# A change to a kernel

A Trainium2 kernel in Tile for eight cores. Each change is traced through the code before it is run; then its result is given, and at the end why.

## The inputs

From the reference program:

~~~python
kernel_name = 'mk_adj_resnorm_d1_adj_r2_33b9d9'
_drawn_inputs = setup_float32
def setup_float32(seed: int=0):
    np.random.seed(seed)
    _w = jnp.asarray
    def _rec_inputs():
        import jax
        import jax.numpy as jnp
        _gk = jax.random.key(0)
        x = -0.0001538 + 1 * jax.random.normal(jax.random.fold_in(_gk, 1), (16, 512, 384), jnp.float32)
        _a = jax.random.bernoulli(jax.random.fold_in(_gk, 2), 0.03125, (16, 512, 512))
        _a = jnp.logical_or(_a, jnp.swapaxes(_a, -1, -2))
        _a = jnp.logical_or(_a, jnp.eye(512, dtype=bool))
        _af = _a.astype(jnp.float32)
        _af = _af * jax.random.uniform(jax.random.fold_in(_gk, 3), (16, 512, 512), jnp.float32, 0.05, 4.42607)
        adj = _af
        return (x, adj)
    x, adj = _rec_inputs()
    def _L0_gnn_setup():
        import jax, jax.numpy as jnp
        import numpy as np
        NUM_HEADS = 12
        HIDDEN = 384
        HEAD = HIDDEN // NUM_HEADS
        SCALE = HIDDEN ** (-0.5)
        key = jax.random.key(0)
        ks = jax.random.split(key, 8)
        B, N = (16, 256)
        std = HIDDEN ** (-0.5)
        return {'x': jax.random.normal(ks[0], (B, N, HIDDEN), dtype=jnp.float32), 'encoding_bias': jax.random.normal(ks[1], (B, N, N), dtype=jnp.float32), 'Wq': jax.random.normal(ks[2], (HIDDEN, HIDDEN), dtype=jnp.float32) * std, 'Wk': jax.random.normal(ks[3], (HIDDEN, HIDDEN), dtype=jnp.float32) * std, 'Wv': jax.random.normal(ks[4], (HIDDEN, HIDDEN), dtype=jnp.float32) * std, 'bv': jax.random.normal(ks[5], (HIDDEN,), dtype=jnp.float32) * 0.01, 'Wo': jax.random.normal(ks[6], (HIDDEN, HIDDEN), dtype=jnp.float32) * std, 'bo': jax.random.normal(ks[7], (HIDDEN,), dtype=jnp.float32) * 0.01}
    _L0_gnn_all = _L0_gnn_setup()
    _L0_gnn_in = {k: v for k, v in _L0_gnn_all.items() if k in ('Wq', 'Wk', 'Wv', 'bv', 'Wo', 'bo')}
    del _L0_gnn_all
    return {'x': x, 'adj': adj, 'L0_gnn_Wq': _L0_gnn_in['Wq'], 'L0_gnn_Wk': _L0_gnn_in['Wk'], 'L0_gnn_Wv': _L0_gnn_in['Wv'], 'L0_gnn_bv': _L0_gnn_in['bv'], 'L0_gnn_Wo': _L0_gnn_in['Wo'], 'L0_gnn_bo': _L0_gnn_in['bo']}
def setup_float32(seed=0):
    import zlib
    import numpy as np
    out = dict(_drawn_inputs(seed))
    spreads = {}
    factors = {'L0_gnn_bv': 5.148, 'L0_gnn_bo': 5.682}
    for name, (base, spread) in spreads.items():
        noise = np.random.default_rng([zlib.crc32(name.encode()), seed]).standard_normal(out[name].shape)
        drawn = base * np.exp(spread * noise) if base else spread * noise
        out[name] = jnp.asarray(drawn.astype(out[name].dtype))
    for name, factor in factors.items():
        out[name] = (out[name] * factor).astype(out[name].dtype)
    return out
def setup_inputs():
    return {k: jnp.asarray(v).astype(jnp.bfloat16) for k, v in setup_float32(0).items()}
~~~

## The kernel

This version passes the check below.

~~~python
from contextlib import ExitStack
from concourse import mybir
import concourse.bass as bass
from concourse.kernels.custom_comms.mesh import tile_mesh_allgather_device
from concourse.masks import make_identity
F32 = mybir.dt.float32
BF = mybir.dt.bfloat16
AF = mybir.ActivationFunctionType
ALU = mybir.AluOpType
ET = mybir.EngineType
NB, N, C, H, D = 2, 512, 384, 12, 32
NT = N // 128
SCALE = float(C) ** -0.5
EPS = 1e-5
PBUFS = 20
RDY = dict(w0=4000, x0a=2850, x0b=3750, a00=4900, a01=6400, w12=8200, wv=9700, x1=11300, a1=13400, wo=14650, xb=6250, end=14650)
NBUSY = 1
ORDER = """
xt00:Q wqk0:P xt01:P wqk0.e:D xt01.e:D xt00.e:A E00.e:A q00a:Q k00a:Q q00a.e:D k00a.e:A k00b:Q k00b.e:D s0:P
E01.e:A xb:G q00b:P am0:D x0:A k01:P q00b.e:D s1:P x1:A x2:A x3:A k01.e:D q01:P q01.e:D q02:P s2:P q02.e:D
v11:P k02:P x4:A m0:G m1:D v11.e:D s3:P v03:P k02.e:D x5:A x6:A m2:D v02:P v03.e:D x7:A v02.e:D s4:P m3:G v01:P
m6:D m5:G x8:A v01.e:D x9:A v00:P s5:P m7:D q10:P q11:Q m8:D v00.e:D x11:A enter:G x10:A q10.e:D m9:G k10:P
s6:P v12:P q11.e:D k10.e:D E10.e:A m4:D pv0:P m11:G m10:D x12:A v12.e:D x13:A pv2:P s7:P x14:A pv4:P x15:A
pv1:P m13:D r00:D n00:D pv3:P m14:D s8:P pv5:P x16:A r10:D n10:D v13:P v13.e:D s9:P m12:G x17:A ob1:P k12:P
am1:D ob0:Q x18:A ob1.e:D q12:Q m15:G x19:A ob0.e:D k12.e:D E11.e:A y0:P s10:P yc0:A m19:D q12.e:D y1:P ck0:D
bn0:D pv6:P x20:A yc1:A m16:D ba0:D pv7:P s11:P m20:D m17:G x21:A m18:G bn1:D x22:A k11:P rs0:G ap0:D pv8:P
ba1:D snd0:G s12:P m21:D r20:D x23:A k11.e:D rs1:G x24:A x25:A n20:D s13:P ap1:D m22:D x26:A m23:D ob2:P pv9:P
pv10:P ob2.e:D m24:D pv11:P s14:P x27:A r30:D n30:D y2:P x28:A x29:A v10:P m27:D yc2:D snd1:G m25:G v10.e:D
s15:P x30:A m26:G bn2:D ob3:P pv12:P ob3.e:D y3:P x31:A yc3:A ba2:D rs2:G m28:D m29:D s16:P x32:A ap2:D pv13:P
bn3:D pv14:P ba3:D x33:A s17:P r40:D snd2:G rs3:G x34:A m31:D n40:D ap3:D ob4:P snd3:G m30:D s18:P x35:A x36:A
pv15:P m32:G ob4.e:D y4:P s19:P m33:D m34:D m36:G m35:D yc4:D x37:A x38:A pv16:P bn4:D x39:A pv17:P r50:D ba4:D
n50:D rs4:G m37:D s20:P ob5:P x40:A ob5.e:D y5:P m38:D s21:P x41:A yc5:A ap4:G pv18:P m39:D w0:P pv19:P m40:D
bn5:D snd4:G ba5:D ck1:D m41:D x42:A x43:A ck2:D s22:P x44:A ck3:D x45:A pv20:P rs5:G s23:P ap5:D snd5:G m42:D
r60:D n60:D ob6:P x46:A x47:A m43:G m44:D m45:D pv21:Q pv22:P cl0:D ob6.e:D cl1:D y6:Q cl2:D r70:D n70:D m47:D
m46:G yc6:A oa7:P pv23:Q oa7.e:D bn6:D y17:Q r72:D ba6:D n72:D cl3:D cl4:D ob7:P ob7.e:D cz0:D rs6:A ap6:D y7:P
snd6:G cz1:D bn7:D ba7:D cz2:D cz3:D ce7:D cz4:D rs7:A ap7:D snd7:G
""".split()
def input_shard_spec():
    s = ("core_a", "core_b", "hbm")
    return {"x": (s, None, None), "adj": (s, None, None)}
def kernel(tc, ins, outs):
    nc = tc.nc
    x, adj, out = ins["x"], ins["adj"], outs[0]
    Wq, Wk, Wv, Wo = (ins["L0_gnn_" + n] for n in ("Wq", "Wk", "Wv", "Wo"))
    bv, bo = ins["L0_gnn_bv"], ins["L0_gnn_bo"]
    with (
        tc.sbuf_pool(name="cst", bufs=1) as cst,
        tc.sbuf_pool(name="pp", bufs=PBUFS) as ppool,
        tc.sbuf_pool(name="wk", bufs=3) as wk,
        tc.psum_pool(name="psS", bufs=3) as psS,
        tc.psum_pool(name="psM", bufs=2) as psM,
    ):
        x_sb = [cst.tile([128, NT, C], BF, name=f"x{b}") for b in range(NB)]
        aT = [cst.tile([128, NT, N], BF, name=f"aT{b}") for b in range(NB)]
        wqk_sb = cst.tile([128, 2, C], BF, name="wqk")
        xT = [cst.tile([128, 3, N], BF, name=f"xT{b}") for b in range(NB)]
        wqkT0 = cst.tile([128, 2, 3, 128], BF, name="wqkT0")
        wqkT12 = cst.tile([128, 2, 3, 256], BF, name="wqkT12")
        wvT = cst.tile([128, 3, C], BF, name="wvT")
        woT = cst.tile([128, 3, C], BF, name="woT")
        qT = [[cst.tile([128, N], BF, name=f"qT{b}{g}") for g in range(3)] for b in range(NB)]
        kT = [[cst.tile([128, N], BF, name=f"kT{b}{g}") for g in range(3)] for b in range(NB)]
        E = [[cst.tile([128, 2, NT, 128], BF, name=f"E{b}{i}") for i in range(2)] for b in range(NB)]
        V = [[cst.tile([128, H, D + 1], BF, name=f"V{b}{m}") for m in range(NT)] for b in range(NB)]
        osb = [[cst.tile([128, C], BF, name=f"o{b}{t}") for t in range(NT)] for b in range(NB)]
        CW = [C] * 7 + [C + 2]
        res = [cst.tile([128, CW[u]], BF, name=f"res{u}") for u in range(8)]
        recv = [cst.tile([128, 8, CW[u]], BF, name=f"recv{u}") for u in range(8)]
        rall = cst.tile([128, 96], F32, name="rall")
        chk = cst.tile([128, 96], F32, name="chk")
        cnt = cst.tile([128, 4], F32, name="cnt")
        amn = cst.tile([128, NT * N], BF, name="amn")
        amin_f = cst.tile([128, 2], F32, name="amin_f")
        esum = cst.tile([128, 4], F32, name="esum")
        flag = cst.tile([1, 1], mybir.dt.int32, name="flag")
        ones = cst.tile([128, 1], BF, name="ones")
        bvb = cst.tile([128, C], BF, name="bvb")
        bo_p = cst.tile([128, C], BF, name="bo_p")
        row0 = cst.tile([128, 128], BF, name="row0")
        bob = cst.tile([128, C], BF, name="bob")
        xb = cst.tile([128, NT, C], BF, name="xb")
        ident = cst.tile([128, 128], BF, name="ident")
        epsb = cst.tile([128, 1], F32, name="epsb")
        mhalf = cst.tile([128, 1], F32, name="mhalf")
        nc.gpsimd.memset(bo_p[:], 0.0)
        xr = lambda b, t0, t1: x[b, t0 * 128 : t1 * 128].rearrange("(t p) c -> p t c", p=128)
        tr = nc.sync.dma_start_transpose
        nc.scalar.dma_start(out=wqk_sb[:, 0], in_=Wq[0:128])
        nc.scalar.dma_start(out=wqk_sb[:, 1], in_=Wk[0:128])
        nc.scalar.dma_start(out=bvb[:], in_=bv[None, :].to_broadcast([128, C]))
        nc.scalar.dma_start(out=bob[:], in_=bo[None, :].to_broadcast([128, C]))
        nc.sync.dma_start(out=x_sb[0][:, 0:2], in_=xr(0, 0, 2))
        nc.sync.dma_start(out=x_sb[0][:, 2:4], in_=xr(0, 2, 4))
        for h in range(2):
            tr(out=aT[0][:, :, h * 256 : h * 256 + 256], in_=adj[0, h * 256 : h * 256 + 256])
        tr(out=wqkT12[:, 0], in_=Wq[128:C])
        tr(out=wqkT12[:, 1], in_=Wk[128:C])
        tr(out=wvT[:], in_=Wv[:, :])
        tr(out=xT[1][:], in_=x[1])
        tr(out=aT[1][:], in_=adj[1])
        tr(out=woT[:], in_=Wo[:, :])
        nc.sync.dma_start(out=x_sb[1][:], in_=xr(1, 0, 4))
        nc.sync.dma_start(out=bo_p[0:1, :], in_=bo[None, :])
        make_identity(nc, ident[:])
        for b in range(NB):
            for m in range(NT):
                nc.gpsimd.memset(V[b][m][:, :, D : D + 1], 1.0)
        nc.gpsimd.memset(row0[:], 0.0)
        nc.gpsimd.memset(row0[0:1, :], 1.0)
        nc.gpsimd.memset(epsb[:], EPS)
        nc.gpsimd.memset(mhalf[:], -0.5)
        nc.gpsimd.memset(ones[:], 1.0)
        nc.gpsimd.memset(res[7][:, C:], 0.0)
        nc.scalar.preload_act_table_set("natural_log_exp_and_others")
        EV = {"DVE": nc.vector.tensor_copy, "ACT": lambda out, in_: nc.scalar.activation(out=out, in_=in_, func=AF.Copy), "POOL": nc.gpsimd.tensor_copy}
        ELT = {"DVE": nc.vector, "POOL": nc.gpsimd}
        T = {}
        steps = {}
        def add(name, fn):
            steps[name] = fn
        def mtile(key, w, dt, e):
            k = 2 if dt == BF else 1
            ps = psS.tile([128, 1024 * k], dt, name="S", tag="S") if e == "PES" else psM.tile([128, 512 * k], dt, name="m", tag="m")
            T[key] = ps[:, 0:w]
            return T[key]
        def transposes(name, blocks, dst, deps, ready=0, a=None):
            n = len(blocks)
            def pe(e):
                ps = mtile(name, n * 128, BF, e)
                for i, blk in enumerate(blocks):
                    nc.tensor.transpose(ps[:, i * 128 : (i + 1) * 128], blk, ident[:])
            def ev(e):
                s = T.pop(name)
                EV[e](out=dst, in_=s if a is None else s.rearrange("p (a n) -> p a n", a=a))
            add(name, pe)
            engs = {"DVE": 70 + int(0.52 * 128 * n), "ACT": 180 + int(0.7 * 128 * n)}
            add(name + ".e", ev)
        def wqkT(g, i, ct):
            return wqkT12[:, i, ct, (g - 1) * 128 : g * 128] if g else wqkT0[:, i, ct, :]
        def proj(b, g, i, half=None):
            dst = (qT, kT)[i][b][g]
            name = f"{'qk'[i]}{b}{g}" + ("" if half is None else "ab"[half])
            cols = slice(0, N) if half is None else slice(half * 256, half * 256 + 256)
            w = cols.stop - cols.start
            def pe(e):
                ps = mtile(name, w, F32, e)
                for ct in range(3):
                    nc.tensor.matmul(ps[:], lhsT=wqkT(g, i, ct), rhs=xT[b][:, ct, cols], start=(ct == 0), stop=(ct == 2))
            def ev(e):
                EV[e](out=dst[:, cols], in_=T.pop(name))
            xs_ = [] if b else [f"xt0{h}.e" for h in range(2) if half is None or h == half]
            add(name, pe)
            add(name + ".e", ev)
        def vproj(b, m):
            name = f"v{b}{m}"
            def pe(e):
                ps = mtile(name, C, F32, e)
                for ct in range(3):
                    nc.tensor.matmul(ps[:], lhsT=xT[b][:, ct, m * 128 : (m + 1) * 128], rhs=wvT[:, ct, :], start=(ct == 0), stop=(ct == 2))
            def ev(e):
                nc.vector.tensor_tensor(
                    out=V[b][m][:, :, 0:D],
                    in0=T.pop(name).rearrange("p (h d) -> p h d", h=H),
                    in1=bvb[:].rearrange("p (h d) -> p h d", h=H),
                    op=ALU.add,
                )
            add(name, pe)
            add(name + ".e", ev)
        def emake(b, i, ready):
            name = f"E{b}{i}"
            def ev(e):
                nc.scalar.activation(
                    out=E[b][i][:], in_=aT[b][:, :, i * 256 : i * 256 + 256].rearrange("p m (t n) -> p t m n", t=2),
                    func=AF.Exp, accum_out=esum[:, 2 * b + i : 2 * b + i + 1],
                )
            add(f"{name}.e", ev)
        seq = [(b, t, g) for b in range(NB) for ts in (([0, 1], [2], [3]) if b == 0 else ([0], [1], [2], [3])) for g in range(3) for t in ts]
        NS = len(seq)
        slot = {s: k for k, s in enumerate(seq)}
        def attention(k):
            b, t, g = seq[k]
            def sc(e):
                S = [psS.tile([128, 2, NT, 128], F32, name="S", tag="S") for _ in range(2)]
                for m in range(NT):
                    for j in range(4):
                        r = slice(32 * j, 32 * j + 32)
                        nc.tensor.matmul(
                            S[j // 2][:, j % 2, m, :],
                            lhsT=kT[b][g][r, m * 128 : (m + 1) * 128],
                            rhs=qT[b][g][r, t * 128 : (t + 1) * 128],
                            start=True, stop=True, tile_position=(32 * j, 0),
                        )
                T["S", k] = S
            add(f"s{k}", sc)
            for s in range(2):
                def ex(e, s=s):
                    p = ppool.tile([128, 2, NT * 128], BF, name="p", tag="p")
                    nc.scalar.activation(out=p[:].rearrange("p a n -> p (a n)"), in_=T["S", k][s][:].rearrange("p a m n -> p (a m n)"), func=AF.Exp, scale=SCALE)
                    T["P", k, s] = p
                def mu(e, s=s):
                    p = T["P", k, s]
                    ELT[e].tensor_tensor(
                        out=p[:], in0=p[:],
                        in1=E[b][t // 2][:, t % 2].rearrange("p m n -> p (m n)")[:, None, :].to_broadcast([128, 2, NT * 128]),
                        op=ALU.mult,
                    )
                i = 2 * k + s
                add(f"x{i}", ex)
                add(f"m{i}", mu)
        def weighted(b, t, gs):
            u, n = b * NT + t, len(gs)
            ks = [slot[b, t, g] for g in gs]
            key = f"{u}{gs[0]}"
            rl = rall[:, u * H + gs[0] * 4 : u * H + (gs[0] + n) * 4][:, :, None]
            def pv(e, i):
                if i == 0:
                    T["O", key] = mtile(("O", key), n * 4 * (D + 1), F32, e).rearrange("p (h d) -> p h d", d=D + 1)
                O = T["O", key]
                for j in range(4):
                    p = T["P", ks[i], j // 2]
                    for m in range(NT):
                        nc.tensor.matmul(O[:, 4 * i + j, :], lhsT=p[:, j % 2, m * 128 : (m + 1) * 128], rhs=V[b][m][:, 4 * gs[i] + j, :], start=(m == 0), stop=(m == NT - 1))
            def recip(e):
                nc.vector.reciprocal(out=rl, in_=T["O", key][:, :, D : D + 1])
            def norm(e):
                nc.vector.tensor_tensor(
                    out=osb[b][t][:, gs[0] * 128 : (gs[0] + n) * 128].rearrange("p (h d) -> p h d", d=D),
                    in0=T.pop(("O", key))[:, :, 0:D], in1=rl.to_broadcast([128, 4 * n, D]), op=ALU.mult,
                )
            for i, k in enumerate(ks):
                deps = [f"m{2 * k}", f"m{2 * k + 1}"] + ([f"pv{ks[i - 1]}"] if i else [f"v{b}{m}.e" for m in range(NT)])
                add(f"pv{k}", lambda e, i=i: pv(e, i))
            add(f"r{key}", recip)
            add(f"n{key}", norm)
        def finish(b, t):
            u = b * NT + t
            last = u == 2 * NT - 1
            ks = [slot[b, t, g] for g in range(3)]
            oT = cst.tile([128, 3, 128], BF, name=f"oT{u}")
            y_sb = cst.tile([128, C], F32, name=f"y{u}")
            rs = wk.tile([128, 1], F32, name="rs", tag=f"rs{u}")
            mv = wk.tile([128, 2], F32, name="mv", tag=f"mv{u}")
            ob = lambda g: osb[b][t][:, g * 128 : (g + 1) * 128]
            for gs in ([0, 1], [2]) if last else ([0, 1, 2],):
                weighted(b, t, gs)
            if last:
                transposes(f"oa{u}", [ob(0), ob(1)], oT[:, 0:2, :].rearrange("p a n -> p (a n)"), [f"n{u}0"])
                transposes(f"ob{u}", [ob(2)], oT[:, 2, :], [f"n{u}2"])
            else:
                transposes(f"ob{u}", [ob(0), ob(1), ob(2)], oT[:].rearrange("p a n -> p (a n)"), [f"n{u}0"])
            def y1(e):
                y = mtile(("y", u), C, F32, e)
                nc.tensor.matmul(y[:], lhsT=ident[:], rhs=(xb if b == 0 else x_sb[b])[:, t, :], start=True, stop=False)
                if b:
                    nc.tensor.matmul(y[:], lhsT=row0[:], rhs=bo_p[:], start=False, stop=False)
                for ct in range(2):
                    nc.tensor.matmul(y[:], lhsT=oT[:, ct, :], rhs=woT[:, ct, :], start=False, stop=False)
                if not last:
                    y2(e)
            def y2(e):
                nc.tensor.matmul(T["y", u][:], lhsT=oT[:, 2, :], rhs=woT[:, 2, :], start=False, stop=True)
            wo = [] if b else ["xb"]
            if last:
                add(f"y1{u}", y1)
                add(f"y{u}", y2)
                yt = f"y1{u}"
            else:
                add(f"y{u}", y1)
                yt = f"y{u}"
            st = wk.tile([128, 6], F32, name="st", tag=f"st{u}")
            def bn(e):
                nc.vector.bn_stats(out=st[:], in_=(T["y", u] if last else y_sb)[:])
            def ba(e):
                nc.vector.bn_aggr(out=mv[:], in_=st[:])
            def yc(e):
                EV[e](out=y_sb[:], in_=T["y", u][:])
            def rstd(e):
                if e == "ACT":
                    nc.scalar.activation(out=rs[:], in_=mv[:, 1:2], func=AF.Ln, bias=epsb[:])
                    nc.scalar.activation(out=rs[:], in_=rs[:], func=AF.Exp, scale=-0.5)
                    return
                nc.gpsimd.tensor_scalar(out=rs[:], in0=mv[:, 1:2], scalar1=EPS, scalar2=None, op0=ALU.add)
                nc.gpsimd.tensor_tensor(out=rs[:], in0=rs[:], in1=mhalf[:], op=ALU.pow)
            def center(e):
                nc.vector.tensor_scalar(out=y_sb[:], in0=T["y", u], scalar1=mv[:, 0:1], scalar2=None, op0=ALU.subtract)
            def apply(e):
                if last:
                    nc.vector.tensor_scalar(out=res[u][:, 0:C], in0=y_sb[:], scalar1=rs[:], scalar2=None, op0=ALU.mult)
                else:
                    ELT[e].tensor_scalar(out=res[u][:, 0:C], in0=y_sb[:], scalar1=mv[:, 0:1], scalar2=rs[:], op0=ALU.subtract, op1=ALU.mult)
            def send(e):
                parts = [(slice(0, 64), u), (slice(64, 128), u + 1)] if last else [(slice(0, 128), u)]
                inc = [cc.remote_dma_broadcast_einops(recv[u][p], res[u][p], remote_sem=cc.sems[i], repeat="R p f -> S p R f") for p, i in parts]
                for n, (p, i) in zip(inc, parts):
                    cc.wait_inc(cc.sems[i], n, acquire=[recv[u][p]])
                    nc.sync.dma_start(out=out.rearrange("(r b) (t p) c -> b t p r c", b=NB, p=128)[b, t, p], in_=recv[u][p, :, 0:C])
            add(f"bn{u}", bn)
            add(f"ba{u}", ba)
            if last:
                add(f"rs{u}", rstd)
                add(f"ce{u}", center)
                add(f"ap{u}", apply)
            else:
                add(f"yc{u}", yc)
                add(f"rs{u}", rstd)
                add(f"ap{u}", apply)
            add(f"snd{u}", send)
        def xb_add(e):
            ELT[e].tensor_tensor(out=xb[:], in0=x_sb[0][:], in1=bob[:][:, None, :].to_broadcast([128, NT, C]), op=ALU.add)
        add("xb", xb_add)
        def amin(b):
            def low(e):
                src = aT[b][:].rearrange("p m n -> p (m n)")
                nc.vector.tensor_scalar(out=amn[:], in0=src, scalar1=0.0, scalar2=3e38, op0=ALU.add, op1=ALU.min, accum_out=amin_f[:, b : b + 1])
            add(f"am{b}", low)
        def chain(name, deps, ops):
            for i, (f, d) in enumerate(ops):
                add(f"{name}{i}", f)
            return f"{name}{len(ops) - 1}"
        def in_range(k0, k1, count):
            r, ck = rall[:, k0:k1], chk[:, k0:k1]
            V_, d = nc.vector, 70 + (k1 - k0)
            return [
                (lambda e: V_.tensor_scalar(out=ck, in0=r, scalar1=1.0 / N - 2e-6, scalar2=None, op0=ALU.is_lt), d),
                (lambda e: V_.scalar_tensor_tensor(out=ck, in0=r, scalar=1.0 / N + 2e-6, in1=ck, op0=ALU.is_gt, op1=ALU.add), d),
                (lambda e: V_.scalar_tensor_tensor(out=ck, in0=r, scalar=1e-30, in1=ck, op0=ALU.is_ge, op1=ALU.mult), d),
                (lambda e: V_.scalar_tensor_tensor(out=ck, in0=r, scalar=1e5, in1=ck, op0=ALU.is_le, op1=ALU.mult, accum_out=count), d + 70),
            ]
        def checks():
            V_, X = nc.vector, mybir.AxisListType.X
            c = lambda i: cnt[:, i : i + 1]
            e_ok = chain("ck", ["am0", "am1"] + [f"E{b}{i}.e" for b in range(NB) for i in range(2)], [
                (lambda e: V_.tensor_reduce(out=c(2), in_=amin_f[:], axis=X, op=ALU.min), 70),
                (lambda e: V_.tensor_reduce(out=c(3), in_=esum[:], axis=X, op=ALU.add), 70),
                (lambda e: V_.tensor_scalar(out=c(3), in0=c(3), scalar1=1e25, scalar2=None, op0=ALU.is_le), 70),
                (lambda e: V_.scalar_tensor_tensor(out=c(2), in0=c(2), scalar=-57.0, in1=c(3), op0=ALU.is_ge, op1=ALU.mult), 70),
            ])
            early = chain("cl", [e_ok] + [f"r{u}0" for u in range(6)], in_range(0, 72, c(0)) + [(lambda e: V_.tensor_tensor(out=c(0), in0=c(0), in1=c(2), op=ALU.mult), 70)])
            return chain("cz", [early, "r60", "r70", "r72"], in_range(72, 96, c(1)) + [
                (lambda e: V_.tensor_scalar(out=res[7][:, C : C + 1], in0=c(1), scalar1=c(0), scalar2=95.5, op0=ALU.add, op1=ALU.is_lt), 80),
            ])
        def warm(e):
            ps = mtile("warm", 512, F32, e)
            for i in range(5):
                nc.tensor.matmul(ps[:], lhsT=wz[:, 0:128], rhs=wz[:], start=True, stop=True)
        def busy(e):
            ps = mtile("busy", 512, F32, e)
            for i in range(2):
                nc.tensor.matmul(ps[:], lhsT=wz[:, 0:128], rhs=wz[:], start=True, stop=True)
        for i in range(NBUSY):
            add(f"w{i}", busy)
        wz = cst.tile([128, 512], BF, name="wz")
        nc.vector.memset(wz[:], 0.0)
        xblk = lambda b, h: [x_sb[b][:, t, ct * 128 : (ct + 1) * 128] for ct in range(3) for t in (2 * h, 2 * h + 1)]
        for h, rdy in ((0, RDY["x0a"]), (1, RDY["x0b"])):
            transposes(f"xt0{h}", xblk(0, h), xT[0][:, :, h * 256 : h * 256 + 256], [], rdy, a=3)
        wblk = [wqk_sb[:, k, ct * 128 : (ct + 1) * 128] for k in range(2) for ct in range(3)]
        transposes("wqk0", wblk, wqkT0[:].rearrange("p a c d -> p (a c d)"), [], RDY["w0"])
        add("enter", lambda e: None)
        for b in range(NB):
            for g in range(3):
                for i in (1, 0):
                    for half in (0, 1) if b == g == 0 else (None,):
                        proj(b, g, i, half)
            for i in range(2):
                emake(b, i, RDY["a1" if b else f"a0{i}"])
            for m in range(NT):
                vproj(b, m)
        for k in range(NS):
            attention(k)
        for b in range(NB):
            amin(b)
            for t in range(NT):
                finish(b, t)
        checks()
        mine = nc.dram_tensor("mine", [NB, N, C], BF)
        every = nc.dram_tensor("every", [8 * NB, N, C], BF)
        def guarded():
            a_f = cst.tile([128, N], F32, name="a_f")
            e_b = cst.tile([128, N], BF, name="e_b")
            eT = cst.tile([128, NT, 128], BF, name="eT")
            sm = cst.tile([128, 8], F32, name="sm")
            qs = cst.tile([128, 128], BF, name="qs")
            ks = cst.tile([128, N], BF, name="ks")
            vs = cst.tile([128, NT, 128], BF, name="vs")
            og = cst.tile([128, 128], BF, name="og")
            xt = cst.tile([128, C], BF, name="xt")
            flat = lambda u: recv[u][:].rearrange("p r c -> p (r c)")[:, 0 : 3 * N]
            qf, kf = (flat(u).rearrange("p (g n) -> p g n", g=3) for u in (0, 1))
            vf = flat(2).rearrange("p (m c) -> p m c", m=NT)
            oT_all = flat(3)
            xi, y_b = x_sb[0], res[0]
            ai = cst.tile([128, NT, N], BF, name="ai")
            with tc.For_i(0, NB) as bb:
                nc.sync.dma_start(out=xi[:], in_=x[bass.ds(bb, 1)].rearrange("o (t p) c -> p (o t) c", p=128))
                nc.sync.dma_start(out=ai[:], in_=adj[bass.ds(bb, 1)].rearrange("o (t p) c -> p (o t) c", p=128))
                for h in range(2):
                    ps = psM.tile([128, 6, 128], BF, name="gx", tag="m")
                    for i in range(6):
                        nc.tensor.transpose(ps[:, i, :], xi[:, 2 * h + i % 2, (i // 2) * 128 : (i // 2 + 1) * 128], ident[:])
                    nc.vector.tensor_copy(out=xT[0][:, :, h * 256 : h * 256 + 256], in_=ps[:].rearrange("p (a t) n -> p a (t n)", a=3))
                for g in range(3):
                    for i, dst in ((0, qf), (1, kf)):
                        ps = psM.tile([128, N], F32, name="gq", tag="m")
                        for ct in range(3):
                            nc.tensor.matmul(ps[:], lhsT=wqkT(g, i, ct), rhs=xT[0][:, ct, :], start=(ct == 0), stop=(ct == 2))
                        nc.vector.tensor_copy(out=dst[:, g, :], in_=ps[:])
                for m in range(NT):
                    ps = psM.tile([128, C], F32, name="gv", tag="m")
                    for ct in range(3):
                        nc.tensor.matmul(ps[:], lhsT=xT[0][:, ct, m * 128 : (m + 1) * 128], rhs=wvT[:, ct, :], start=(ct == 0), stop=(ct == 2))
                    nc.vector.tensor_tensor(out=vf[:, m, :], in0=ps[:], in1=bvb[:], op=ALU.add)
                with tc.For_i(0, NT * 3) as tg:
                    tt, gg = tg // 3, tg % 3
                    nc.vector.tensor_copy(out=qs[:], in_=qf[:, bass.ds(gg, 1), bass.ds(tt * 128, 128)].rearrange("p o n -> p (o n)"))
                    nc.vector.tensor_copy(out=ks[:], in_=kf[:, bass.ds(gg, 1), :].rearrange("p o n -> p (o n)"))
                    nc.vector.tensor_copy(out=vs[:], in_=vf[:, :, bass.ds(gg * 128, 128)])
                    for j in range(4):
                        r = slice(32 * j, 32 * j + 32)
                        S = psM.tile([128, N], F32, name="gs", tag="m")
                        nc.tensor.matmul(S[:], lhsT=qs[r, :], rhs=ks[r, :], start=True, stop=True, tile_position=(32 * j, 0))
                        nc.vector.scalar_tensor_tensor(out=a_f[:], in0=S[:], scalar=SCALE, in1=ai[:, bass.ds(tt, 1), :].rearrange("p o n -> p (o n)"), op0=ALU.mult, op1=ALU.add)
                        nc.vector.tensor_reduce(out=sm[:, 0:1], in_=a_f[:], axis=mybir.AxisListType.X, op=ALU.max)
                        nc.vector.tensor_reduce(out=sm[:, 1:2], in_=a_f[:], axis=mybir.AxisListType.X, op=ALU.min)
                        nc.vector.tensor_tensor(out=sm[:, 2:3], in0=sm[:, 0:1], in1=sm[:, 1:2], op=ALU.subtract)
                        nc.vector.tensor_tensor(out=sm[:, 2:3], in0=sm[:, 2:3], in1=sm[:, 0:1], op=ALU.logical_or)
                        nc.vector.tensor_scalar(out=sm[:, 3:4], in0=sm[:, 0:1], scalar1=-3e38, scalar2=-1.0, op0=ALU.max, op1=ALU.mult)
                        nc.scalar.activation(out=e_b[:], in_=a_f[:], func=AF.Exp, bias=sm[:, 3:4], accum_out=sm[:, 4:5])
                        nc.vector.tensor_scalar(out=sm[:, 4:5], in0=sm[:, 4:5], scalar1=1e-30, scalar2=None, op0=ALU.max)
                        nc.vector.reciprocal(out=sm[:, 5:6], in_=sm[:, 4:5])
                        nc.vector.tensor_tensor(out=sm[:, 5:6], in0=sm[:, 5:6], in1=sm[:, 2:3], op=ALU.mult)
                        ps = psM.tile([128, NT, 128], BF, name="ge", tag="m")
                        for m in range(NT):
                            nc.tensor.transpose(ps[:, m, :], e_b[:, m * 128 : (m + 1) * 128], ident[:])
                        nc.vector.tensor_copy(out=eT[:], in_=ps[:])
                        O = psM.tile([128, D], F32, name="go", tag="m")
                        for m in range(NT):
                            nc.tensor.matmul(O[:], lhsT=eT[:, m, :], rhs=vs[:, m, r], start=(m == 0), stop=(m == NT - 1))
                        nc.vector.tensor_scalar(out=og[:, r], in0=O[:], scalar1=sm[:, 5:6], scalar2=None, op0=ALU.mult)
                    ps = psM.tile([128, 128], BF, name="gt", tag="m")
                    nc.tensor.transpose(ps[:], og[:], ident[:])
                    nc.vector.tensor_copy(out=oT_all[:, bass.ds(tg * 128, 128)], in_=ps[:])
                with tc.For_i(0, NT) as tt:
                    nc.vector.tensor_copy(out=eT[:, 0:3, :].rearrange("p c n -> p (c n)"), in_=oT_all[:, bass.ds(tt * 384, 384)])
                    nc.vector.tensor_copy(out=xt[:], in_=xi[:, bass.ds(tt, 1), :].rearrange("p o n -> p (o n)"))
                    y = psM.tile([128, C], F32, name="gy", tag="m")
                    nc.tensor.matmul(y[:], lhsT=ident[:], rhs=xt[:], start=True, stop=False)
                    nc.tensor.matmul(y[:], lhsT=row0[:], rhs=bo_p[:], start=False, stop=False)
                    for ct in range(3):
                        nc.tensor.matmul(y[:], lhsT=eT[:, ct, :], rhs=woT[:, ct, :], start=False, stop=(ct == 2))
                    st = cst.tile([128, 6], F32, name="gst")
                    nc.vector.bn_stats(out=st[:], in_=y[:])
                    nc.vector.bn_aggr(out=sm[:, 6:8], in_=st[:])
                    nc.gpsimd.tensor_scalar(out=sm[:, 0:1], in0=sm[:, 7:8], scalar1=EPS, scalar2=None, op0=ALU.add)
                    nc.gpsimd.tensor_tensor(out=sm[:, 0:1], in0=sm[:, 0:1], in1=mhalf[:], op=ALU.pow)
                    nc.vector.tensor_scalar(out=y_b[:, 0:C], in0=y[:], scalar1=sm[:, 6:7], scalar2=sm[:, 0:1], op0=ALU.subtract, op1=ALU.mult)
                    nc.sync.dma_start(out=mine[bass.ds(bb, 1)].rearrange("o (t p) c -> (o t) p c", p=128)[bass.ds(tt, 1)].rearrange("o p c -> p (o c)"), in_=y_b[:, 0:C])
            tile_mesh_allgather_device(tc, every[:], mine[:], replica_groups=[list(range(8))])
            nc.sync.dma_start(out=out[:, :, :], in_=every[:])
        engines = {ET.PE, ET.Activation, ET.DVE, ET.Pool}
        with ExitStack() as stack:
            with tc.manual_schedule(engines=engines):
                warm(None)
                for step in ORDER:
                    name, e = step.split(":")
                    if name == "enter":
                        cc = stack.enter_context(tc.collective(replica_groups=[list(range(8))], shared_outs=[r[:] for r in recv], sems=9))
                    steps[name]({"P": "PE", "Q": "PES", "A": "ACT", "D": "DVE", "G": "POOL"}[e])
        bad = psM.tile([1, 8], F32, name="bad", tag="m")
        nc.tensor.matmul(bad[:], lhsT=ones[:], rhs=recv[7][:, :, C], start=True, stop=True)
        nc.vector.tensor_reduce(out=flag[:], in_=bad[:], axis=mybir.AxisListType.X, op=ALU.max)
        v = nc.values_load(flag[0:1, 0:1], min_val=0, max_val=128)
        with tc.If(v > 0):
            guarded()
~~~

## The check

Each version is built for the chip and then run in the instruction-level simulator with its race detector on. The run must end, and the outputs must be finite and agree with the reference within bounds. A version can fail by a data race, a semaphore race, a deadlock, NaN or inf, wrong values, a read of memory that it has not written, or a refusal by the build. The simulator fills memory that was never written with NaN and refuses most reads of bytes that still belong to an earlier tile. Tile gives a tile its slot at its first write; tiles of one tag take their slots in the order in which the code first writes them, while other ready work may be reordered; a deadlock over slots is found when the kernel is built.

## Change 1, to the kernel above

~~~diff
--- before.py
+++ after.py
@@ -15,25 +15,26 @@
 PBUFS = 20
 RDY = dict(w0=4000, x0a=2850, x0b=3750, a00=4900, a01=6400, w12=8200, wv=9700, x1=11300, a1=13400, wo=14650, xb=6250, end=14650)
 NBUSY = 1
+ADDED = (7,)
 ORDER = """
-xt00:Q wqk0:P xt01:P wqk0.e:D xt01.e:D xt00.e:A E00.e:A q00a:Q k00a:Q q00a.e:D k00a.e:A k00b:Q k00b.e:D s0:P
-E01.e:A xb:G q00b:P am0:D x0:A k01:P q00b.e:D s1:P x1:A x2:A x3:A k01.e:D q01:P q01.e:D q02:P s2:P q02.e:D
-v11:P k02:P x4:A m0:G m1:D v11.e:D s3:P v03:P k02.e:D x5:A x6:A m2:D v02:P v03.e:D x7:A v02.e:D s4:P m3:G v01:P
-m6:D m5:G x8:A v01.e:D x9:A v00:P s5:P m7:D q10:P q11:Q m8:D v00.e:D x11:A enter:G x10:A q10.e:D m9:G k10:P
-s6:P v12:P q11.e:D k10.e:D E10.e:A m4:D pv0:P m11:G m10:D x12:A v12.e:D x13:A pv2:P s7:P x14:A pv4:P x15:A
-pv1:P m13:D r00:D n00:D pv3:P m14:D s8:P pv5:P x16:A r10:D n10:D v13:P v13.e:D s9:P m12:G x17:A ob1:P k12:P
-am1:D ob0:Q x18:A ob1.e:D q12:Q m15:G x19:A ob0.e:D k12.e:D E11.e:A y0:P s10:P yc0:A m19:D q12.e:D y1:P ck0:D
-bn0:D pv6:P x20:A yc1:A m16:D ba0:D pv7:P s11:P m20:D m17:G x21:A m18:G bn1:D x22:A k11:P rs0:G ap0:D pv8:P
-ba1:D snd0:G s12:P m21:D r20:D x23:A k11.e:D rs1:G x24:A x25:A n20:D s13:P ap1:D m22:D x26:A m23:D ob2:P pv9:P
-pv10:P ob2.e:D m24:D pv11:P s14:P x27:A r30:D n30:D y2:P x28:A x29:A v10:P m27:D yc2:D snd1:G m25:G v10.e:D
-s15:P x30:A m26:G bn2:D ob3:P pv12:P ob3.e:D y3:P x31:A yc3:A ba2:D rs2:G m28:D m29:D s16:P x32:A ap2:D pv13:P
-bn3:D pv14:P ba3:D x33:A s17:P r40:D snd2:G rs3:G x34:A m31:D n40:D ap3:D ob4:P snd3:G m30:D s18:P x35:A x36:A
-pv15:P m32:G ob4.e:D y4:P s19:P m33:D m34:D m36:G m35:D yc4:D x37:A x38:A pv16:P bn4:D x39:A pv17:P r50:D ba4:D
-n50:D rs4:G m37:D s20:P ob5:P x40:A ob5.e:D y5:P m38:D s21:P x41:A yc5:A ap4:G pv18:P m39:D w0:P pv19:P m40:D
-bn5:D snd4:G ba5:D ck1:D m41:D x42:A x43:A ck2:D s22:P x44:A ck3:D x45:A pv20:P rs5:G s23:P ap5:D snd5:G m42:D
-r60:D n60:D ob6:P x46:A x47:A m43:G m44:D m45:D pv21:Q pv22:P cl0:D ob6.e:D cl1:D y6:Q cl2:D r70:D n70:D m47:D
-m46:G yc6:A oa7:P pv23:Q oa7.e:D bn6:D y17:Q r72:D ba6:D n72:D cl3:D cl4:D ob7:P ob7.e:D cz0:D rs6:A ap6:D y7:P
-snd6:G cz1:D bn7:D ba7:D cz2:D cz3:D ce7:D cz4:D rs7:A ap7:D snd7:G
+xt00:Q wqk0:P xt01:P xt00.e:D wqk0.e:D xt01.e:D k00a:Q E00.e:A k00a.e:A q00a:P q00a.e:D k00b:P k00b.e:D E01.e:A
+s0:P q00b:P x0:A xb:G k01:P s1:P x1:A q00b.e:D q01:P x2:A k01.e:D k02:P m0:D q01.e:D s2:P v01:P x3:A x4:A
+k02.e:D q02:P s3:P x5:A v01.e:D q02.e:D q12:P m2:G az1:D x6:A x7:A s4:P v00:P q12.e:D m1:G x8:A m6:D m3:D v10:P
+s5:P v00.e:D v10.e:D m5:D q10:P x9:A x10:A m4:G v02:P q10.e:D x11:A v02.e:D m7:D s6:P v12:P v03:P v12.e:D m9:G
+x12:A x13:A v03.e:D s7:P v13:P m11:D x14:A pv1:P x15:A pv3:P s8:P m8:G m10:D enter:G v13.e:D pv5:P m12:D r10:D
+pv0:P pv2:P x16:A s9:P x17:A x18:A m15:D m14:G pv4:P x19:A n10:D m16:D ob1:P r00:D ob1.e:D n00:D s10:P m13:D
+ob0:P ob0.e:D y1:P yc1:D m17:G bn1:D ba1:D m19:G rs1:G x20:A k10:Q k11:P k10.e:D x21:A k11.e:D E11.e:A y0:Q
+yc0:D ap1:D s11:P bn0:D v11:P E10.e:A v11.e:D ba0:D k12:P x22:A m20:G snd1:G x23:A s12:P rs0:G q11:P k12.e:D
+m21:D x24:A q11.e:A m18:D pv6:P pv7:P x25:A ap0:D s13:P pv8:P pv9:P m23:D x26:A pv10:P r20:D x27:A m22:G snd0:G
+pv11:P m24:D s14:P n20:D r30:D m25:G n30:D ob2:P ob2.e:D x28:A ob3:P y2:P m26:D ob3.e:D s15:P m27:G x29:A yc2:A
+y3:P m28:D x30:A x31:A m29:D bn2:D yc3:D pv12:P ba2:D s16:P pv13:P x32:A pv14:P w0:P bn3:D s17:P ba3:D r40:D
+x33:A rs2:G rs3:G x34:A ap2:D n40:D x35:A ob4:P s18:P m32:D ap3:D snd2:G x36:A ob4.e:D m31:D az0:G m30:D y4:P
+x37:A m33:D snd3:G m34:G m35:D az2:G pv15:P yc4:D bn4:D s19:P pv16:P pv17:P r50:D x38:A s20:P ba4:D n50:D ob5:P
+x39:A m36:D ob5.e:D x40:A az3:D m37:D b42:P y5:P rs4:G m39:D m38:D x41:A b43:P ap4:G s21:P pv18:P yc5:A x42:A
+x43:A b44:P bn5:D ba5:D snd4:G m41:D rs5:G b45:P s22:P pv19:P x44:A m40:D az4:G ap5:D x45:A pv20:P b46:P b47:P
+r60:D az5:D s23:P n60:D cy0:D cy1:D ob6:P ob6.e:D pv21:P cl0:D x46:A pv22:P cl1:D x47:A cl2:D y6:P r70:D n70:D
+oa7:P snd5:G cl3:D cl4:D oa7.e:D yc6:A pv23:Q bn6:D r72:D ba6:D y17:P n72:D cz0:D ob7:Q rs6:A ob7.e:D ap6:D
+y7:P bn7:D ba7:D cz1:D ce7:D rs7:A cz2:D cz3:D cz4:D snd6:G ap7:D snd7:G
 """.split()
 def input_shard_spec():
     s = ("core_a", "core_b", "hbm")
@@ -70,8 +71,6 @@
         chk = cst.tile([128, 96], F32, name="chk")
         cnt = cst.tile([128, 4], F32, name="cnt")
         amn = cst.tile([128, NT * N], BF, name="amn")
-        amin_f = cst.tile([128, 2], F32, name="amin_f")
-        esum = cst.tile([128, 4], F32, name="esum")
         flag = cst.tile([1, 1], mybir.dt.int32, name="flag")
         ones = cst.tile([128, 1], BF, name="ones")
         bvb = cst.tile([128, C], BF, name="bvb")
@@ -147,7 +146,13 @@
                 for ct in range(3):
                     nc.tensor.matmul(ps[:], lhsT=wqkT(g, i, ct), rhs=xT[b][:, ct, cols], start=(ct == 0), stop=(ct == 2))
             def ev(e):
-                EV[e](out=dst[:, cols], in_=T.pop(name))
+                ps = T.pop(name)
+                if i:
+                    EV[e](out=dst[:, cols], in_=ps)
+                elif e == "ACT":
+                    nc.scalar.activation(out=dst[:, cols], in_=ps, func=AF.Copy, scale=SCALE)
+                else:
+                    nc.vector.tensor_scalar(out=dst[:, cols], in0=ps, scalar1=SCALE, scalar2=None, op0=ALU.mult)
             xs_ = [] if b else [f"xt0{h}.e" for h in range(2) if half is None or h == half]
             add(name, pe)
             add(name + ".e", ev)
@@ -171,7 +176,7 @@
             def ev(e):
                 nc.scalar.activation(
                     out=E[b][i][:], in_=aT[b][:, :, i * 256 : i * 256 + 256].rearrange("p m (t n) -> p t m n", t=2),
-                    func=AF.Exp, accum_out=esum[:, 2 * b + i : 2 * b + i + 1],
+                    func=AF.Exp,
                 )
             add(f"{name}.e", ev)
         seq = [(b, t, g) for b in range(NB) for ts in (([0, 1], [2], [3]) if b == 0 else ([0], [1], [2], [3])) for g in range(3) for t in ts]
@@ -179,8 +184,9 @@
         slot = {s: k for k, s in enumerate(seq)}
         def attention(k):
             b, t, g = seq[k]
+            added = b * NT + t in ADDED
             def sc(e):
-                S = [psS.tile([128, 2, NT, 128], F32, name="S", tag="S") for _ in range(2)]
+                S = T["S", k] if added else [psS.tile([128, 2, NT, 128], F32, name="S", tag="S") for _ in range(2)]
                 for m in range(NT):
                     for j in range(4):
                         r = slice(32 * j, 32 * j + 32)
@@ -188,14 +194,25 @@
                             S[j // 2][:, j % 2, m, :],
                             lhsT=kT[b][g][r, m * 128 : (m + 1) * 128],
                             rhs=qT[b][g][r, t * 128 : (t + 1) * 128],
-                            start=True, stop=True, tile_position=(32 * j, 0),
+                            start=not added, stop=not added or m == NT - 1, tile_position=(32 * j, 0),
                         )
                 T["S", k] = S
-            add(f"s{k}", sc)
+            def bias(e, s):
+                S = psS.tile([128, 2, NT, 128], F32, name="S", tag="S")
+                T.setdefault(("S", k), []).append(S)
+                for j in range(2):
+                    nc.tensor.matmul(S[:, j], lhsT=ident[:], rhs=aT[b][:, :, t * 128 : (t + 1) * 128], start=True, stop=False)
+            deps = ([f"q00{'ab'[t // 2]}.e", "k00a.e", "k00b.e"] if b == g == 0 else [f"q{b}{g}.e", f"k{b}{g}.e"]) + ([f"s{k - 1}"] if k else [])
+            if added:
+                for s in range(2):
+                    add(f"b{2 * k + s}", lambda e, s=s: bias(e, s))
+                add(f"s{k}", sc)
+            else:
+                add(f"s{k}", sc)
             for s in range(2):
                 def ex(e, s=s):
                     p = ppool.tile([128, 2, NT * 128], BF, name="p", tag="p")
-                    nc.scalar.activation(out=p[:].rearrange("p a n -> p (a n)"), in_=T["S", k][s][:].rearrange("p a m n -> p (a m n)"), func=AF.Exp, scale=SCALE)
+                    nc.scalar.activation(out=p[:].rearrange("p a n -> p (a n)"), in_=T["S", k][s][:].rearrange("p a m n -> p (a m n)"), func=AF.Exp)
                     T["P", k, s] = p
                 def mu(e, s=s):
                     p = T["P", k, s]
@@ -206,7 +223,8 @@
                     )
                 i = 2 * k + s
                 add(f"x{i}", ex)
-                add(f"m{i}", mu)
+                if not added:
+                    add(f"m{i}", mu)
         def weighted(b, t, gs):
             u, n = b * NT + t, len(gs)
             ks = [slot[b, t, g] for g in gs]
@@ -228,7 +246,7 @@
                     in0=T.pop(("O", key))[:, :, 0:D], in1=rl.to_broadcast([128, 4 * n, D]), op=ALU.mult,
                 )
             for i, k in enumerate(ks):
-                deps = [f"m{2 * k}", f"m{2 * k + 1}"] + ([f"pv{ks[i - 1]}"] if i else [f"v{b}{m}.e" for m in range(NT)])
+                deps = [f"{'x' if u in ADDED else 'm'}{2 * k + s}" for s in range(2)] + ([f"pv{ks[i - 1]}"] if i else [f"v{b}{m}.e" for m in range(NT)])
                 add(f"pv{k}", lambda e, i=i: pv(e, i))
             add(f"r{key}", recip)
             add(f"n{key}", norm)
@@ -308,11 +326,18 @@
         def xb_add(e):
             ELT[e].tensor_tensor(out=xb[:], in0=x_sb[0][:], in1=bob[:][:, None, :].to_broadcast([128, NT, C]), op=ALU.add)
         add("xb", xb_add)
-        def amin(b):
-            def low(e):
-                src = aT[b][:].rearrange("p m n -> p (m n)")
-                nc.vector.tensor_scalar(out=amn[:], in0=src, scalar1=0.0, scalar2=3e38, op0=ALU.add, op1=ALU.min, accum_out=amin_f[:, b : b + 1])
-            add(f"am{b}", low)
+        def largest():
+            half = NT * N // 2
+            f0, f1 = (aT[b][:].rearrange("p m n -> p (m n)") for b in range(NB))
+            def level(lo, hi, in0, in1):
+                return lambda e: ELT[e].tensor_tensor(out=amn[:, lo:hi], in0=in0, in1=in1, op=ALU.abs_max)
+            add("az0", level(0, half, f0[:, :half], f1[:, :half]))
+            add("az1", level(half, 2 * half, f0[:, half:], f1[:, half:]))
+            w = half
+            for i in range(2, 6):
+                add(f"az{i}", level(0, w, amn[:, 0:w], amn[:, w : 2 * w]))
+                w //= 2
+            return "az5", w * 2
         def chain(name, deps, ops):
             for i, (f, d) in enumerate(ops):
                 add(f"{name}{i}", f)
@@ -329,11 +354,10 @@
         def checks():
             V_, X = nc.vector, mybir.AxisListType.X
             c = lambda i: cnt[:, i : i + 1]
-            e_ok = chain("ck", ["am0", "am1"] + [f"E{b}{i}.e" for b in range(NB) for i in range(2)], [
-                (lambda e: V_.tensor_reduce(out=c(2), in_=amin_f[:], axis=X, op=ALU.min), 70),
-                (lambda e: V_.tensor_reduce(out=c(3), in_=esum[:], axis=X, op=ALU.add), 70),
-                (lambda e: V_.tensor_scalar(out=c(3), in0=c(3), scalar1=1e25, scalar2=None, op0=ALU.is_le), 70),
-                (lambda e: V_.scalar_tensor_tensor(out=c(2), in0=c(2), scalar=-57.0, in1=c(3), op0=ALU.is_ge, op1=ALU.mult), 70),
+            low, w = largest()
+            e_ok = chain("cy", [low], [
+                (lambda e: V_.tensor_reduce(out=c(2), in_=amn[:, 0:w], axis=X, op=ALU.max), 70 + w),
+                (lambda e: V_.tensor_scalar(out=c(2), in0=c(2), scalar1=57.0, scalar2=None, op0=ALU.is_le), 70),
             ])
             early = chain("cl", [e_ok] + [f"r{u}0" for u in range(6)], in_range(0, 72, c(0)) + [(lambda e: V_.tensor_tensor(out=c(0), in0=c(0), in1=c(2), op=ALU.mult), 70)])
             return chain("cz", [early, "r60", "r70", "r72"], in_range(72, 96, c(1)) + [
@@ -362,14 +386,13 @@
                 for i in (1, 0):
                     for half in (0, 1) if b == g == 0 else (None,):
                         proj(b, g, i, half)
-            for i in range(2):
+            for i in (i for i in range(2) if not {b * NT + 2 * i, b * NT + 2 * i + 1} <= set(ADDED)):
                 emake(b, i, RDY["a1" if b else f"a0{i}"])
             for m in range(NT):
                 vproj(b, m)
         for k in range(NS):
             attention(k)
         for b in range(NB):
-            amin(b)
             for t in range(NT):
                 finish(b, t)
         checks()
~~~

### Trace

1. Hunks in order.
 - `ADDED = (7,)` and a new ORDER: the issue order on four engines and the first-write order of tags `S`, `m`, `p`.
 - `amin_f` and `esum` disappear.
 - The q evacuation now multiplies by `SCALE`.
 - `emake` loses its `accum_out`.
 - `attention`: for tile u=7, `bias` writes the adjacency into PSUM, the scores accumulate, and no `m` step exists; every `ex` loses `scale=SCALE`.
 - `weighted` changes only `deps`, which `add` never uses.
 - `largest` replaces `amin`: `az0`..`az5` on `amn`.
 - `cy0`, `cy1` replace `ck0`..`ck3`.
 - `emake` is filtered by ADDED.

2. Names. Does ORDER request a missing step or omit a needed one? u=7 is b=1, t=3, slots k=21, 22, 23, so the new names are `b42`..`b47` and the missing ones `m42`..`m47`. ORDER holds m0 to m41 each once, no later m, and all six b steps. `E11.e` is needed by u=6; the filter tests `{6, 7} <= {7}`, false, so it is built. The `ck` and `am` names are gone from both sides. Closed.

3. Scale. Is any q left unscaled or scaled twice? Every q passes through `ev` with `i == 0`: DVE uses `tensor_scalar` by SCALE, and `q11.e:A` uses an activation Copy with `scale=SCALE`, which the engine's func(scale*in+bias) form allows. k stays plain. `guarded()` recomputes its own qf without SCALE and applies `scalar=SCALE` itself, so it is consistent. Scaling before the bf16 rounding leaves the relative error the same size.

4. Bias orientation. `aT[p, m, n]` is adj[n, m*128+p]. `rhs=aT[b][:, :, t*128:(t+1)*128]` through `ident` gives out[p, m, n] with p the key and n the query, the layout of `S[..][:, j%2, m, :]`. With t=3 the columns are 384..511. Output is 4*128 = 512 fp32, exactly one 2 KiB bank, within the matmul limit.

5. PSUM bits. Does a score overwrite the bias, or one head's start clear another's? Trips for k=21: b42 makes S[0], writes bank 0 then bank 1 with `start=True`; b43 does the same for S[1]. Each start clears only its own bank and sets all 512 columns on four quadrants. Scores then run with `start=not added` = False: m=0, j=0 adds in S[0] bank 0 columns 0..127; m=1, j=2 adds in S[1] bank 0 columns 128..255; m=3, j=3 adds in S[1] bank 1 columns 384..511 with stop. The Trainium skill's page on PSUM says a matmul without first_mm adds where the bit is set, and last_mm has no effect. The m=0..2 pieces therefore lack nothing by having no stop. Sum is scaled score plus adjacency, and `ex` takes exp of it: the value exp(s)*exp(adj) formerly produced by `mu`.

6. Row tiles. Can two row tiles write one bank at once? Row tile j owns bank (j//2, j%2), so the four never meet. The full-array bias precedes in queue order, and it occupies every row group; the TensorE page says MATMULs start and complete in order. No conflict follows.

7. `S` slots, three of two banks each. Tiles: xt00, k00a freed by their evacuations before s0. s1 needs two while x1 is pending: x0 came first, so 1+2 = 3. s5: x9 pending, 3. s9: x17 pending, 3. k10:Q: x21 pending, 2. y0:Q freed by yc0 before s11. s20: x39 pending, 3. Then x39 and x40 precede b42; with x41 pending, b42 makes 2. x41 precedes b43. s21 adds no tile. b44 comes after x42, x43; b45 makes 2; x44, x45 precede b46, b47. pv23:Q follows x47; ob7:Q follows n72. No tile awaits a reader listed after it.

8. `m` slots, two. Is there ever a third live tile? warm has no reader; wqk0 and xt01 are evacuated. q00b+k01, k01+q01, q01+k02, k02+v01, v01+q02, q12+v00, v00+v10, q10+v02, v12+v03, v13+O10: two each, evacuations between. v13.e frees before pv0: O10+O00. n10 precedes ob1; n00 precedes ob0. k12+q11; then both evacuated before pv6 (q11.e is just before). O20+O30; n20, n30 precede ob2. ob3+y2; yc2 precedes y3; O40+busy; y4+O50; yc4 and n50 precede ob5; y5+O60; yc5 and n60 precede ob6. O70+y6; n70 before oa7, so y6+oa7; yc6 before y17. Closed at two.

9. `p` slots, 20. x20 needs a slot freed: pv0 to pv5 all precede it, freeing twelve. x32 follows pv6 to pv11; x40 follows pv12 to pv14. For u=7, pv21 follows x42, x43 and x44, x45 precede pv22, x46, x47 precede pv23. Fits.

10. Reads before writes. pv1, the first V[0] reader, follows v00.e to v03.e. pv12 follows v10.e to v13.e. s13 follows q11.e; s12 follows q10.e and k10.e. m24 follows E10.e, m36 follows E11.e. y17 follows oa7.e, y7 follows ob7.e. Sends: snd1 before snd0, but each after its `ap` and after `enter`, with its own `cc.sems[u]`; snd7 follows cz4, which writes `res[7][:, C]`. Every core has the same order.

11. `largest`. Is the final width right? half=1024: az0 writes 0..1023 on POOL, az1 writes 1024..2047 on DVE. az2 folds w=1024, az3 512, az4 256, az5 128; w becomes 64 and the return is 128. `cy0` reads `amn[:, 0:128]`, written by az5. Alternating POOL and DVE reads are tile dependencies, which get semaphores. All operands are SBUF from partition 0, so POOL has no PSUM operand. The Trainium skill does not say whether POOL takes `abs_max`; POOL already runs `pow`. This stays a small doubt.

12. Flag. adj is at most about 4.43, so `is_le 57.0` gives 1; c(0) = 72*1, c(1) = 24, 96 < 95.5 is false, flag 0. cl0 follows r50; cz0 follows r72. The row sums of u=7 are still the same softmax sums, so `in_range` sees like values.

13. Weighing. No ordering, slot or value fault was found. The riskiest new access is the score matmul with `start=not added` upon the bias bank; it is closed by the bias's `start=True` over all 512 columns and the row-tile-per-bank index `S[j // 2][:, j % 2, m, :]`. Remaining doubt is a build refusal of `abs_max` on POOL, or a group rule over the missing stops. A pass is forecast.

Verdict before the run: it passes the check (chance of passing: 86 in 100).

### Result

The version was refused by the build.

~~~text
AssertionError: tensor_tensor on nc.gpsimd: abs_max with in0 dt.bfloat16, in1 dt.bfloat16 and out dt.bfloat16 has no Pool-engine datapath: with a floating-point out the Pool engine runs only pow, or add, subtract and mult on floating-point inputs (neuron-cc: NCC_IBIR766 "the Pool engine only supports pow/add/subtract/mult for float TensorTensor", or NCC_IXCG966 / NCC_IXCG083 when in0 is a 32- or 64-bit integer); use nc.vector.tensor_tensor
~~~

## Trying a fix

The message refuses `abs_max` in a `tensor_tensor` on `nc.gpsimd` with bfloat16 inputs and output. Only `level` in `largest` uses that operation: `ELT[e].tensor_tensor(... op=ALU.abs_max)`, where `aT` and `amn` are both `BF`. The added ORDER entries `az0:G`, `az2:G` and `az4:G` turn `e` into "POOL", so three of the six levels go to an engine that, in a `tensor_tensor` with a floating-point output, runs only pow, add, subtract and mult. Step 11 left this as a small doubt and reasoned from `pow`, which is on that short list. `az1:D` stands before `az0:G` in ORDER and was built without refusal. A repair must move all three levels to an engine that has the operation. Changing their letters to D keeps ORDER truthful; routing `level` to `nc.vector` would leave three false letters.

~~~diff
--- before.py
+++ after.py
@@ -29,8 +29,8 @@
 pv11:P m24:D s14:P n20:D r30:D m25:G n30:D ob2:P ob2.e:D x28:A ob3:P y2:P m26:D ob3.e:D s15:P m27:G x29:A yc2:A
 y3:P m28:D x30:A x31:A m29:D bn2:D yc3:D pv12:P ba2:D s16:P pv13:P x32:A pv14:P w0:P bn3:D s17:P ba3:D r40:D
-x33:A rs2:G rs3:G x34:A ap2:D n40:D x35:A ob4:P s18:P m32:D ap3:D snd2:G x36:A ob4.e:D m31:D az0:G m30:D y4:P
-x37:A m33:D snd3:G m34:G m35:D az2:G pv15:P yc4:D bn4:D s19:P pv16:P pv17:P r50:D x38:A s20:P ba4:D n50:D ob5:P
+x33:A rs2:G rs3:G x34:A ap2:D n40:D x35:A ob4:P s18:P m32:D ap3:D snd2:G x36:A ob4.e:D m31:D az0:D m30:D y4:P
+x37:A m33:D snd3:G m34:G m35:D az2:D pv15:P yc4:D bn4:D s19:P pv16:P pv17:P r50:D x38:A s20:P ba4:D n50:D ob5:P
 x39:A m36:D ob5.e:D x40:A az3:D m37:D b42:P y5:P rs4:G m39:D m38:D x41:A b43:P ap4:G s21:P pv18:P yc5:A x42:A
-x43:A b44:P bn5:D ba5:D snd4:G m41:D rs5:G b45:P s22:P pv19:P x44:A m40:D az4:G ap5:D x45:A pv20:P b46:P b47:P
+x43:A b44:P bn5:D ba5:D snd4:G m41:D rs5:G b45:P s22:P pv19:P x44:A m40:D az4:D ap5:D x45:A pv20:P b46:P b47:P
 r60:D az5:D s23:P n60:D cy0:D cy1:D ob6:P ob6.e:D pv21:P cl0:D x46:A pv22:P cl1:D x47:A cl2:D y6:P r70:D n70:D
 oa7:P snd5:G cl3:D cl4:D oa7.e:D yc6:A pv23:Q bn6:D r72:D ba6:D y17:P n72:D cz0:D ob7:Q rs6:A ob7.e:D ap6:D
~~~

All six levels now run on the Vector engine, which accepted `az1` already. They keep their places in ORDER, so `az0` and `az1` still precede `az2`, and each later fold precedes its reader up to `cy0`. No tile, slot or PSUM access changes, and a step moved within one consistent list adds no cycle of waits. The remaining risk is a fault the refusal hid, above all the score matmuls added onto the bias banks with missing stops. Chance of passing: 85 in 100.

The patched version stopped with an error in the simulator.

~~~text
concourse.bass_interp.WorkerFailure: Worker process crashed during simulation: 1 (exit code 1), 2 (exit code 1), 3 (exit code 1), 4 (exit code 1), 5 (exit code 1), 6 (exit code 1), 7 (exit code 1), 8 (exit code 1)
Worker 1 raised NotImplementedError: DVE TensorTensor wait:S[DMAHW4_88]>=32 out=[dt.bfloat16@amn_171_set+1024:[[2048, 128], [1, 1024]]] in=[dt.bfloat16@aT0_111_set+1024:[[2048, 128], [1, 1024]], dt.bfloat16@aT1_112_set+1024:[[2048, 128], [1, 1024]]] op=AluOpType.abs_max  update:S[DVE_88]++1 layer=timed_kernel: abs_max has no VectorE implementation on trn2 (neuron-cc rejects it); use GpSimd
(The other workers' errors are in this exception's `raised`, and on stderr.)
~~~

### A second try, on top of the first

The first cause was right about Pool, but its patch fell short: the build had accepted `az1:D`, while the simulator has no `abs_max` for the Vector engine. The message's output `amn_171_set+1024` with inputs `aT0_111_set+1024` and `aT1_112_set+1024`, 1024 columns each, is `az1`, whose columns are `half` to `2 * half`. Its hint towards GpSimd contradicts the build's refusal for bfloat16. So `op=ALU.abs_max` in `level` is the fault for all six levels. A repair must keep the largest magnitude from both ends, so plain max over the inputs would loosen the bound of 57. For inputs a and b, max(-a, a), then max with b, then max with -b gives it exactly, in place. `az0` and `az1` leave values of at least 0, so `az2` to `az5` need only max.

~~~diff
--- before.py
+++ after.py
@@ -331,10 +331,15 @@
             f0, f1 = (aT[b][:].rearrange("p m n -> p (m n)") for b in range(NB))
             def level(lo, hi, in0, in1):
-                return lambda e: ELT[e].tensor_tensor(out=amn[:, lo:hi], in0=in0, in1=in1, op=ALU.abs_max)
+                o = amn[:, lo:hi]
+                def both(e):
+                    nc.vector.scalar_tensor_tensor(out=o, in0=in0, scalar=-1.0, in1=in0, op0=ALU.mult, op1=ALU.max)
+                    nc.vector.tensor_tensor(out=o, in0=o, in1=in1, op=ALU.max)
+                    nc.vector.scalar_tensor_tensor(out=o, in0=in1, scalar=-1.0, in1=o, op0=ALU.mult, op1=ALU.max)
+                return both
             add("az0", level(0, half, f0[:, :half], f1[:, :half]))
             add("az1", level(half, 2 * half, f0[:, half:], f1[:, half:]))
             w = half
             for i in range(2, 6):
-                add(f"az{i}", level(0, w, amn[:, 0:w], amn[:, w : 2 * w]))
+                add(f"az{i}", lambda e, w=w: nc.vector.tensor_tensor(out=amn[:, 0:w], in0=amn[:, 0:w], in1=amn[:, w : 2 * w], op=ALU.max))
                 w //= 2
             return "az5", w * 2
~~~

No `abs_max` remains, and negation and max are exact on bfloat16 values, so `cy0` and `cy1` test the same magnitude against 57. Each in-place operand covers exactly the output's elements, and `w=w` fixes each fold's width. No tile is added. The new operations are max as the second step of `scalar_tensor_tensor` and max in `tensor_tensor`; they are likely accepted. Simulation ended early in the run, so the added-bias scores, with their missing stops, remain untested and are the main risk. Chance of passing: 84 in 100.

The patched version passed the check.

The passing run confirms that magnitudes built from mult and max are accepted; it was not on a chip. The patch cures the fault, keeps both ends of the bound of 57, and adds two instructions each to `az0` and `az1`. It gives up the Pool share of `largest`. The first forecast's "which accepted `az1` already" held only for the build: the Vector engine lacks `abs_max`, so no move of the levels between the two engines could be the repair.

## Why change 1 failed

Two rules decide the case, both from the messages. On Pool, a `tensor_tensor` with a floating-point output runs only pow, add, subtract and mult. On the Vector engine of trn2, `abs_max` has no implementation, and neuron-cc rejects it. For these `BF` tiles, then, neither engine that `level` was given could run any of the six levels. The second rule showed only once the three Pool levels had moved.

Before the change no line used `abs_max`. `amin` read each `aT` with add and min on `nc.vector` for the lower end, and `esum` guarded the upper end.

On a chip. The build refuses this version, so no program exists and nothing reaches a chip.

The trace in hindsight. Step 11 went wrong. It reached the right place, leaned on "POOL already runs `pow`" and left the question as "a small doubt". Running one operation on an engine says nothing of another. It also asked nothing about the Vector engine, which had three of the six levels and lacked the operation too.

What is printed gave a reason to stay open. In the earlier kernel the Pool `tensor_tensor` calls use only `ALU.mult` in `mu`, `ALU.add` in `xb_add` and `ALU.pow` in `rstd` and `guarded`, and `abs_max` appears nowhere on any engine. All six `az` steps were an unproven pair of engine and operation, so the 86 was too high. Step 13 did name the Pool refusal as a remaining doubt.

Its other doubt, scores without a stop before `m == NT - 1`, is in neither message, and the patched version passed with those lines untouched. It passed, too, with the order of ORDER kept and only three engine letters changed, so the slot and order counts of steps 7 to 10 were not the fault.

To carry over. When a change brings in an ALU operation that the kernel has not run before, settle it for every engine that gets it, with the instruction and dtype, and for the simulator as well as the build. For a `tensor_tensor` with a floating-point output Pool allows only pow, add, subtract and mult, and the Vector engine on trn2 has no `abs_max`.
